# A change to a kernel

A Trainium2 kernel in raw Bass. Each change is traced through the code before it is run; then its result is given, and at the end why.

## The inputs

From the reference program:

~~~python
kernel_name = 'mk_decoder_preln_d4_seqx_r4_7c845e'
~~~

The reference program's inputs, by name, type and shape:

~~~text
x: float32 [16, 128, 256]
ctx_1024: float32 [16, 128, 256]
mask_BxS2_bf1: bool [16, 128]
mask_BxSxS2_bk0: bool [16, 128, 128]
L0_attn_Wq: float32 [256, 256]
L0_attn_Wk: float32 [256, 256]
L0_attn_Wv: float32 [256, 256]
L0_attn_Wp: float32 [256, 256]
L0_attn_bp: float32 [256]
L0_xattn_Wq: float32 [256, 256]
L0_xattn_bq: float32 [256]
L0_xattn_Wk: float32 [256, 256]
L0_xattn_bk: float32 [256]
L0_xattn_Wv: float32 [256, 256]
L0_xattn_bv: float32 [256]
L0_xattn_Wo: float32 [256, 256]
L0_xattn_bo: float32 [256]
L0_ffn_router_w: float32 [8, 256]
L0_ffn_w_gate: float32 [8, 512, 256]
L0_ffn_w_up: float32 [8, 512, 256]
L0_ffn_w_down: float32 [8, 256, 512]
L1_attn_qkv_w: float32 [768, 256]
L1_attn_o_w: float32 [256, 256]
L1_attn_norm1_w: float32 [256]
L1_attn_norm2_w: float32 [256]
L1_attn_in_w: float32 [64, 256]
L1_attn_out_w: float32 [256, 64]
L1_attn_A_log: float32 [64, 16]
L1_attn_Bp_w: float32 [16, 64]
L1_attn_Cp_w: float32 [16, 64]
L1_attn_dt_w: float32 [64, 64]
L1_attn_dt_b: float32 [64]
L1_attn_gate_w: float32 [64, 256]
L1_xattn_Wq: float32 [256, 256]
L1_xattn_Wkv: float32 [512, 256]
L1_xattn_Wo: float32 [256, 256]
L1_xattn_nbias: float32 [1]
L1_ffn_shared_gate: float32 [512, 256]
L1_ffn_shared_up: float32 [512, 256]
L1_ffn_shared_down: float32 [256, 512]
L1_ffn_gate_w: float32 [8, 256, 512]
L1_ffn_up_w: float32 [8, 256, 512]
L1_ffn_down_w: float32 [8, 512, 256]
L1_ffn_router_w: float32 [8, 256]
L1_ffn_routing_bias: float32 [8]
L2_attn_Wq: float32 [256, 1024]
L2_attn_Wk: float32 [256, 1024]
L2_attn_Wv: float32 [256, 1024]
L2_attn_Wo: float32 [1024, 256]
L2_attn_bo: float32 [256]
L2_ffn_W1: float32 [256, 1024]
L2_ffn_b1: float32 [1024]
L2_ffn_quantum_phases: float32 [1024]
L2_ffn_quantum_weights_real: float32 [1024]
L2_ffn_quantum_weights_imag: float32 [1024]
L2_ffn_W2: float32 [1024, 256]
L2_ffn_b2: float32 [256]
L3_attn_Wq: float32 [256, 256]
L3_attn_bq: float32 [256]
L3_attn_Wk: float32 [2, 256, 256]
L3_attn_bk: float32 [2, 256]
L3_attn_Wv: float32 [2, 256, 256]
L3_attn_bv: float32 [2, 256]
L3_attn_Wo: float32 [256, 256]
L3_attn_bo: float32 [256]
L3_attn_ln_g: float32 [256]
L3_attn_ln_b: float32 [256]
L3_xattn_Wq: float32 [256, 1024]
L3_xattn_Wk: float32 [256, 1024]
L3_xattn_Wv: float32 [256, 1024]
L3_xattn_Wk_ip: float32 [256, 1024]
L3_xattn_Wv_ip: float32 [256, 1024]
L3_xattn_Wk_ap: float32 [256, 1024]
L3_xattn_Wv_ap: float32 [256, 1024]
L3_xattn_Wo: float32 [1024, 256]
L3_xattn_bo: float32 [256]
L3_xattn_rel_k: float32 [33, 64]
L3_xattn_rel_v: float32 [33, 64]
L3_xattn_alpha: float32 []
L3_xattn_beta: float32 []
L3_ffn_W1: float32 [1024, 256]
L3_ffn_b1: float32 [1024]
L3_ffn_W2: float32 [256, 1024]
L3_ffn_b2: float32 [256]
~~~

## The kernel

This version passes the check below. Parts that the changes do not touch are left out, as marked.

~~~python
from contextlib import ExitStack
import numpy as np
import concourse.bass as bass
from concourse import mybir
ALU = mybir.AluOpType
ACT = mybir.ActivationFunctionType
AX = mybir.AxisListType
F32 = mybir.dt.float32
BF16 = mybir.dt.bfloat16
F32R = mybir.dt.float32r
U8 = mybir.dt.uint8
U32 = mybir.dt.uint32
P = 128
NB = 16
D = 256
DC = D // P
H = 16
HD = D // H
HC = H // DC
GB = 4
NG = NB // GB
GT = GB * P
# ... lines 23 to 25 left out
        self.eng, self.sem, self.n, self.base = eng, sem, 0, None
    def sig(self, ins):
        self.n += 1
        ins.then_inc(self.sem, 1)
        return ins
    def wait(self):
        self.eng.wait_ge(self.sem, self.n if self.base is None else self.base + self.n)
    def do(self, ins):
        self.sig(ins)
        self.wait()
    def enter(self, var, per, start=0):
        self.before, self.per, self.n = self.n, per, 0
# ... lines 38 to 47 left out
    def sb(self, name, shape, dt=F32):
        return self.ctx.enter_context(self.nc.sbuf_tensor(f"{self.tag}_{name}", shape, dt))
    def ps(self, name, shape, dt=F32):
        return self.ctx.enter_context(self.nc.psum_tensor(f"{self.tag}_{name}", shape, dt))
    def sem(self, name):
        self.sems.append(self.nc.alloc_semaphore(name=f"{self.tag}_{name}"))
        return self.sems[-1]
# ... lines 55 to 63 left out
def all_row_stats(nc, dve, step, G, st6, batches=range(NB), rows=None):
    rows = G.x if rows is None else rows
    for b in batches:
        ins = nc.vector.bn_stats(out=st6[:, b * 6:(b + 1) * 6], in_=rows[:, b * D:(b + 1) * D])
    step.do(ins)
    for b in batches:
        ins = nc.vector.bn_aggr(out=G.mv[:, b * 2:b * 2 + 2], in_=st6[:, b * 6:(b + 1) * 6])
# ... lines 71 to 94 left out
    G.ready[tag] = L
    G.ahead = G.ahead + L.loads
# ... lines 97 to 100 left out
        held, G.held = G.held[::-1], []
        R.close(*held)
def means(G):
    return G.mv[:, :].rearrange("p (b k) -> p k b", k=2)[:, 0, :]
def variances(G):
    return G.mv[:, :].rearrange("p (b k) -> p k b", k=2)[:, 1, :]
def setup(nc, G, A):
    R = Region(nc, "setup")
    s_load, s_step, s_pool, s_zero = [R.sem(f"x{g}_loaded") for g in range(NG)], R.sem("dve_step"), R.sem("pool_step"), R.sem("zeros_ready")
# ... lines 110 to 112 left out
    def _(sp):
        for g in range(NG):
            sp.dma_start(G.x[:, g * GB * D:(g + 1) * GB * D].rearrange("p (b d) -> p b d", b=GB),
                         A["x"][g * GB:(g + 1) * GB].rearrange("b p d -> p b d")).then_inc(s_load[g], 16)
        for dst, src, sem in G.ahead:
# ... lines 118 to 124 stand in the diff
    def _(pool):
        step = Step(pool, s_pool)
        nc.gpsimd.memset(G.zeros[:, :], 0.0).then_inc(s_zero, 1)
        step.sig(nc.gpsimd.memset(G.ident[:, :], 0.0))
        step.sig(nc.gpsimd.memset(G.triu[:, :], 1.0))
# ... lines 130 to 133 left out
        step.sig(nc.gpsimd.affine_select(out=G.ident[:, :], in_=G.ident[:, :], compare_op=ALU.not_equal, fill=1.0,
                                         base=0, pattern=[[-1, P]], channel_multiplier=1))
        step.sig(nc.gpsimd.affine_select(out=G.triu[:, :], in_=G.triu[:, :], compare_op=ALU.is_ge, fill=0.0,
                                         base=0, pattern=[[1, P]], channel_multiplier=-1))
        step.sig(nc.gpsimd.affine_select(out=G.neg_upper[:, :], in_=G.neg_upper[:, :], compare_op=ALU.is_ge,
                                         fill=-1e30, base=0, pattern=[[-1, P]], channel_multiplier=1))
        step.do(nc.gpsimd.affine_select(out=G.headmask[:, :], in_=G.headmask[:, :], compare_op=ALU.is_ge, fill=0.0,
                                        base=0, pattern=[[-HD, HC]], channel_multiplier=1))
        step.do(nc.gpsimd.affine_select(out=G.headmask[:, :], in_=G.headmask[:, :], compare_op=ALU.is_ge, fill=0.0,
                                        base=HD - 1, pattern=[[HD, HC]], channel_multiplier=-1))
# ... lines 144 to 146 left out
        step = Step(dve, s_step)
# ... lines 148 to 152 left out
    R = Region(nc, "finish")
# ... lines 154 to 165 left out
def transposed_attention(nc, G, A, tag, kind, w, cross=False, out_bias=False):
    relu2 = kind == "relu2"
    early = tag in G.ready
    L = G.ready.pop(tag) if early else attention_loads(nc, G, A, tag)
# ... lines 170 to 174 left out
    G.ahead = []
    R = Region(nc, tag)
    rstd, std, nmr = R.sb("rstd", [P, NB]), R.sb("std", [P, NB]), R.sb("minus_mean", [P, NB])
    st6 = R.sb("st6", [P, 6 * NB])
    mask2, ones2, den_eps = R.sb("mask2", [P, 2]), R.sb("ones2", [P, 64]), R.sb("den_eps", [P, 1])
    xn, xnT = ([R.sb(f"{n}{i}", [P, D]) for i in range(2)] for n in ("xn", "xnT"))
    qk, bd = ([R.sb(f"{n}{i}", [P, 2 * D]) for i in range(2)] for n in ("qk", "bd"))
    V = [R.sb(f"V{i}", [P, 2 * D]) for i in range(4)]
# ... lines 183 to 198 left out
    o_done, den_ready, oT_ready, y_done, biased, x_ready = (R.sem(n) for n in (
        "o_done", "den_ready", "oT_ready", "y_done", "x_biased", "x_ready"))
# ... lines 201 to 208 left out
        for dst, src, sem in loads:
# ... lines 210 to 213 left out
    def _(pool):
        step = Step(pool, p_step)
# ... lines 216 to 235 left out
        def mask_b(b):
            pool.wait_ge(pb_raw, b + 1)
            half = PTb[b % 2][:, :].rearrange("p (h t) -> p h t", h=8)
            nc.gpsimd.tensor_tensor(half, half, G.triu[:, :].unsqueeze(1).to_broadcast([P, 8, P]), ALU.mult).then_inc(pb_ready, 1)
# ... lines 240 to 252 left out
    def _(pe):
# ... lines 254 to 293 left out
        def weigh_values(b):
# ... lines 295 to 299 left out
            for part in range(2):
                for c in range(DC):
                    for e in range(2):
                        for r in range(4):
                            h = 8 * c + 2 * r + e
                            pos = heads(c, r) + e
                            PT = PTa[b % 2] if r < 2 else PTb[b % 2]
# ... lines 307 to 331 left out
    def _(act):
# ... lines 333 to 369 left out
        def square(b, half):
            act.wait_ge((pa_raw, pb_raw)[half], b + 1)
            PT = (PTa, PTb)[half][b % 2][:, :]
# ... lines 373 to 396 left out
    def _(dve):
        step = Step(dve, s_step)
        def normalise(b):
            if b >= 2:
                dve.wait_ge(xt_done, b - 1)
            nc.vector.tensor_scalar(xn[b % 2][:, :], G.x[:, b * D:(b + 1) * D], G.mv[:, b * 2:b * 2 + 1], rstd[:, b:b + 1],
                                    ALU.subtract, ALU.mult).then_inc(xn_ready, 1)
# ... lines 404 to 406 left out
        nc.vector.scalar_tensor_tensor(nmr[:, :], means(G), -1.0, rstd[:, :], ALU.mult, ALU.mult).then_inc(rstd_ready, 1)
# ... lines 408 to 422 left out
        def take_scores(b, half):
# ... lines 424 to 431 left out
            else:
                nc.vector.tensor_tensor(P3, S3, G.triu[:, :].unsqueeze(1).to_broadcast([P, 8, P]), ALU.mult).then_inc(pa_ready, 1)
# ... lines 434 to 470 left out
def softmax_attention(nc, G, A, tag, kind, w, normed="layer", cross=False, biased=False, out_bias=False, saved=None, ahead=()):
    masked = kind == "masked"
    early = tag in G.ready
    L = G.ready.pop(tag) if early else attention_loads(nc, G, A, tag[:3])
    wq, wk, wv, wo = (L.t[n] for n in ("Wq", "Wk", "Wv", "Wo"))
    loads, loaded, NL = ([] if early else L.loads) + G.ahead, L.loaded, L.count()
    G.ahead = []
# ... lines 478 to 480 left out
        G.ahead = []
    R = Region(nc, tag)
    st6 = R.sb("st6", [P, 6 * NB])
    mask2 = R.sb("mask2", [P, 2])
    xn, xnT, oT = ([R.sb(f"{n}{i}", [P, D]) for i in range(2)] for n in ("xn", "xnT", "oT"))
    qk, bd = ([R.sb(f"{n}{i}", [P, 2 * D]) for i in range(2)] for n in ("qk", "bd"))
    NV = 5
    V = [R.sb(f"V{i}", [P, 2 * D]) for i in range(NV)]
    Pn, PT = ([R.sb(f"{n}{i}", [P, H * P]) for i in range(2)] for n in ("Pn", "PT"))
    nmx, den, rden = ([R.sb(f"{n}{i}", [P, H]) for i in range(2)] for n in ("nmx", "den", "rden"))
    if normed == "layer":
        rstd, std = R.sb("rstd", [P, NB]), R.sb("std", [P, NB])
    else:
        nw, std, rstd = L.t["norm"], R.sb("std", [P, NB]), R.sb("rstd", [P, NB])
# ... lines 495 to 504 left out
    zeroed, masks_ready, std_ready, weights_ready = (R.sem(n) for n in ("values_zeroed", "masks_ready", "std_ready", "weights_ready"))
# ... lines 506 to 510 left out
    o_done, oT_ready, y_done, x_biased, x_ready = (R.sem(n) for n in ("o_done", "oT_ready", "y_done", "x_biased", "x_ready"))
# ... lines 512 to 518 left out
        for dst, src, sem in loads:
# ... lines 520 to 522 left out
    def _(pool):
        step = Step(pool, p_step)
        for i in range(NV):
            nc.gpsimd.memset(V[i][:, :], 0.0).then_inc(zeroed, 1)
# ... lines 527 to 556 left out
    def _(pe):
        pe.wait_ge(loaded, NL)
        pe.wait_ge(zeroed, NV)
# ... lines 560 to 725 left out
    def _(dve):
        step = Step(dve, s_step)
        step.do(nc.vector.tensor_reduce(mask2[:, :], two_heads(G), AX.X, ALU.add))
        step.do(nc.vector.tensor_scalar(mask2[:, :], mask2[:, :], scale, None, ALU.mult))
        def normalise_layer(b):
            dve.wait_ge(saved_ready, b // GB + 1)
            xb = G.x[:, b * D:(b + 1) * D]
            nc.vector.tensor_scalar(xb, xb, G.mv[:, b * 2:b * 2 + 1], rstd[:, b:b + 1], ALU.subtract, ALU.mult).then_inc(layer_ready, 1)
        def normalise(b):
# ... lines 735 to 737 left out
            if normed == "layer":
                nc.vector.tensor_scalar(xn[b % 2][:, :], xb, G.mv[:, b * 2:b * 2 + 1], rstd[:, b:b + 1],
                                        ALU.subtract, ALU.mult).then_inc(xn_ready, 1)
            else:
                dve.wait_ge(layer_ready, b + 1)
                nc.vector.tensor_scalar(xn[b % 2][:, :], xb, G.rrms[:, b:b + 1], None, ALU.mult).then_inc(xn_ready, 1)
# ... lines 744 to 747 left out
        if normed == "rms":
            step.do(nc.vector.tensor_tensor(ms[:, :], variances(G), rstd[:, :], ALU.mult))
            nc.vector.tensor_tensor(ms[:, :], ms[:, :], rstd[:, :], ALU.mult).then_inc(ms_ready, 1)
# ... lines 751 to 757 left out
        dve.wait_ge(zeroed, NV)
# ... lines 759 to 795 left out
        def maxima(b, r):
            dve.wait_ge(s_done, b + 1)
            nc.vector.tensor_reduce(nmx[b % 2][:, 4 * r:4 * r + 4], psS[:, r * 512:(r + 1) * 512].rearrange("p (h k) -> p h k", h=4),
                                    AX.X, ALU.max, negate=True).then_inc(max_ready, 1)
# ... lines 800 to 863 left out
def normalised_transpose(nc, G, tag, xT, router=None, logits=None, router_bias=None, loads=(), loaded=None):
    T, NPAIR, NBUF = NB * P, NB // 2, 4
    R = Region(nc, tag)
    rstd, std = R.sb("rstd", [P, NB]), R.sb("std", [P, NB])
    xn = [R.sb(f"xn{i}", [P, 2 * D]) for i in range(NBUF)]
    psX = [R.ps(f"psX{i}", [P, 512]) for i in range(NBUF)]
# ... lines 870 to 878 left out
    def _(sp):
# ... lines 880 to 883 left out
        for dst, src, *own in loads:
            sp.dma_start(dst, src).then_inc(own[0] if own else loaded, 16)
# ... lines 886 to 888 left out
    def _(dve):
        dve.wait_ge(std_ready, 1)
        nc.vector.reciprocal(rstd[:, :], std[:, :]).then_inc(rstd_ready, 1)
# ... lines 892 to 931 left out
    def _(act):
        nc.scalar.activation(std[:, :], variances(G), ACT.Sqrt, bias=G.neg1e5[:, 0:1]).then_inc(std_ready, 1)
        for n in range(NPAIR):
            act.wait_ge(xt_done, n + 1)
            nc.scalar.activation(xT[:, :].rearrange("p (c n) -> p c n", c=DC)[:, :, n * 2 * P:(n + 1) * 2 * P],
                                 psX[n % NBUF][:, :].rearrange("p (c t) -> p c t", c=DC), ACT.Copy).then_inc(xT_ready, 1)
    R.close()
SEG = (77, 16, 35)
# ... lines 940 to 942 left out
IN3 = H * 64
SEG_ROWS = [sum(SEG[:s]) * NB for s in range(3)]
KEY_UNITS = [(s, j) for s in range(3) for j in range(IN3 // P)]
VALUE_TILES = [(s, r0, min(P, NB * SEG[s] - r0)) for s in range(3) for r0 in range(0, NB * SEG[s], P)]
E, F = 8, 512
FC = F // P
WE = 2 * DC * F + FC * D
NT = (2 * NB * P - E) // P + E
def experts(nc, G, A, tag, softmax_router, shared, keys=False, values=()):
    NS = NB if shared else 0
    n_experts = E + (1 if shared else 0)
# ... lines 954 to 960 stand in the diff
    rb = R.sb("rb", [P, E]) if tag + "_rbias" in A else None
    rstd, std = R.sb("rstd", [P, NB]), R.sb("std", [P, NB])
    prob, t1, t2, oh1, oh2, hot, slot, first, counts = (R.sb(n, [P, NB * E]) for n in (
        "prob", "t1", "t2", "oh1", "oh2", "hot", "slot", "first", "counts"))
    m1, m2, key, w1, w2, s1, s2 = (R.sb(n, [P, NB]) for n in ("m1", "m2", "key", "w1", "w2", "s1", "s2"))
    row1, row2 = R.sb("row1", [P, NB], U32), R.sb("row2", [P, NB], U32)
    order, tiles, ends, base = (R.sb(n, [P, E]) for n in ("order", "tiles", "ends", "base"))
    cum, full, past_end = R.sb("cum", [P, 64]), R.sb("full", [P, E * NB]), R.sb("past_end", [P, NT * (E - 1)])
# ... lines 969 to 1006 stand in the diff
        vw_loaded, vv_done, vv_taken = (R.sem(n) for n in ("value_weights_loaded", "values_done", "values_taken"))
        vv_stored = [R.sem(f"values{i}_stored") for i in range(2)]
    block = R.block()
    NR = 16 * (2 if rb is not None else 1)
    NALL = NS + NT
    @block.sync
    def _(sp):
# ... lines 1014 to 1016 left out
        if keys:
            for s, n in enumerate(("", "_ip", "_ap")):
                sp.dma_start(wk[s][:, :], A["l3x_Wk" + n]).then_inc(kw_loaded, 16)
        if shared:
            sp.dma_start(W[:, E * WE:(E + 1) * WE], A[tag + "_w"][E]).then_inc(shared_loaded, 16)
        for e in range(E):
            sp.dma_start(W[:, e * WE:(e + 1) * WE], A[tag + "_w"][e]).then_inc(w_loaded, 16)
        def store_keys(n):
            sp.wait_ge(kk_taken, (n + 1) * HU)
            half = G.KD[n // 2].rearrange("p (b h m) -> p b h m", b=GB, h=2)[:, :, n % 2, :]
            sp.dma_start(half, halves[n].rearrange("p (b m) -> p b m", b=GB)).then_inc(kk_stored[n % 2], 16)
        def load_values():
            sp.dma_start(ck[:, :], A["ctx_packed"]).then_inc(vw_loaded, 16)
            for g in values:
                sp.dma_start(wv[g], A["l3x_Wv" + ("", "_ip", "_ap")[g]]).then_inc(vw_loaded, 16)
# ... lines 1032 to 1043 stand in the diff
        if values and not keys:
# ... lines 1045 to 1057 stand in the diff
            for i in range(2):
                sp.wait_ge(kk_stored[i], 16 * NG)
        if values:
            for n, (s, r0, m) in enumerate(value_tiles):
                sp.wait_ge(vv_taken, 2 * (n + 1))
                sp.dma_start(G.VD[SEG_ROWS[s] + r0:SEG_ROWS[s] + r0 + m, :], Vs[n % 2][0:m, :]).then_inc(vv_stored[n % 2], 16)
            for i in range(2):
                sp.wait_ge(vv_stored[i], 16 * ((len(value_tiles) + 1 - i) // 2))
        sp.wait_ge(r_loaded, NR)
        sp.wait_ge(w_loaded, 16 * E)
        if shared:
# ... lines 1069 to 1076 stand in the diff
            nc.gpsimd.memset(order[:, e:e + 1], float(E - e)).then_inc(const_ready, 1)
        nc.gpsimd.memset(onesf[:, :], 1.0).then_inc(const_ready, 1)
# ... lines 1079 to 1099 stand in the diff
        pe.wait_ge(const_ready, E + 3)
        def xT_of(b, c):
            o = (b % NXT) * D + c * P
            return xT[:, o:o + P]
        def transpose_x(b):
            pe.wait_ge(xn_ready, b + 1)
# ... lines 1106 to 1112 stand in the diff
            for c in range(DC):
                ins = nc.tensor.matmul(psR[:, b * E:(b + 1) * E], xT_of(b, c), rw[:, c * E:(c + 1) * E], start=(c == 0), stop=(c == DC - 1))
            ins.then_inc(r_done, 1)
# ... lines 1116 to 1120 left out
        def count():
            pe.wait_ge(chosen, 1)
            nc.tensor.matmul(psC[:, 0:NB * E], G.triu[:, :], hot[:, :], start=True, stop=True)
            nc.tensor.matmul(psC[:, NB * E:2 * NB * E], onesf[:, :], hot[:, :], start=True, stop=True).then_inc(c_done, 1)
        def transpose_rows(k):
            pe.wait_ge(x_loaded[k % NX], 16 * (k // NX + 1))
# ... lines 1127 to 1130 left out
            ins.then_inc(xt2_done, 1)
# ... lines 1132 to 1137 left out
        def gate(n):
            if n >= NS:
                pe.wait_ge(XT_ready, n - NS + 1)
# ... lines 1141 to 1158 left out
        def down(n):
            pe.wait_ge(hT_ready, n + 1)
            if n >= 1:
                pe.wait_ge(y_ready if n - 1 >= NS else x_ready, n - NS if n - 1 >= NS else n)
# ... lines 1163 to 1189 left out
        if keys:
            for n in range(8, EARLY * HU):
                key_unit(n)
            pe.wait_ge(kk_taken, EARLY * HU)
# ... lines 1194 to 1210 left out
        def banks_free():
            pe.wait_ge(sg_ready, NALL)
            pe.wait_ge(h_ready, NALL)
            pe.wait_ge(hT_ready, NALL)
            pe.wait_ge(XT_ready, NT)
            pe.wait_ge(y_ready, NT)
# ... lines 1217 to 1233 left out
    def _(act):
        nc.scalar.activation(std[:, :], variances(G), ACT.Sqrt, bias=G.neg1e5[:, 0:1]).then_inc(std_ready, 1)
        for b in range(NB):
# ... lines 1237 to 1239 left out
            nc.scalar.activation(xT[:, (b % NXT) * D:(b % NXT + 1) * D], psX[b % 2][:, 0:D], ACT.Copy).then_inc(xT_ready, 1)
# ... lines 1241 to 1252 left out
        def take_rows(k):
            act.wait_ge(xt2_done, k + 1)
            if k >= 2:
                act.wait_ge(u_done, NS + k - 1)
            nc.scalar.activation(XT[k % 2][:, :], psX[k % 2][:, 0:D], ACT.Copy).then_inc(XT_ready, 1)
# ... lines 1258 to 1270 left out
        if keys:
            act.wait_ge(kk_stored[1], 16 * EARLY // 2)
# ... lines 1273 to 1279 left out
        if keys:
            act.wait_ge(y_done, NALL)
            for n in range(EARLY * HU, len(units)):
                take_keys(n)
        if values:
            act.wait_ge(y_done, NALL)
# ... lines 1286 to 1292 left out
    def _(dve):
        step = Step(dve, s_step)
# ... lines 1295 to 1299 left out
        def wide(t):
            return t[:, :].unsqueeze(2).to_broadcast(wide3)
        step.do(nc.vector.memset(cum[:, :], 1.0))
        step.do(nc.vector.tensor_tensor_scan(which[:, :], cum[:, 0:NT], cum[:, 0:NT], -1.0, ALU.mult, ALU.add))
# ... lines 1304 to 1311 stand in the diff
        p3 = by_token(prob)
        if rb is not None:
            step.do(nc.vector.tensor_tensor(p3, logits, rb[:, :].unsqueeze(1).to_broadcast(wide3), ALU.add))
            logits = p3
        if softmax_router:
            step.do(nc.vector.tensor_reduce(m1[:, :], logits, AX.X, ALU.max))
            nc.vector.tensor_tensor(p3, logits, wide(m1), ALU.subtract).then_inc(shifted, 1)
# ... lines 1319 to 1321 left out
        def best(src, mx, hot_):
            tmp = by_token(t1)
            step.do(nc.vector.tensor_reduce(mx[:, :], src, AX.X, ALU.max))
            step.do(nc.vector.tensor_tensor(tmp, src, wide(mx), ALU.is_equal))
            step.do(nc.vector.tensor_tensor(tmp, tmp, order[:, :].unsqueeze(1).to_broadcast(wide3), ALU.mult))
            step.do(nc.vector.tensor_reduce(key[:, :], tmp, AX.X, ALU.max))
# ... lines 1328 to 1365 left out
        step.do(nc.vector.tensor_reduce(which[:, :], past3, AX.X, ALU.add))
        step.do(nc.vector.tensor_scalar(which[:, :], which[:, :], float(WE), None, ALU.mult))
        nc.vector.tensor_copy(offset[:, :], which[:, :]).then_inc(offset_ready, 1)
# ... lines 1369 to 1374 left out
        def take_y(n):
            dve.wait_ge(y_done, n + 1)
            if n < NS:
                xb = G.x[:, n * D:(n + 1) * D]
                nc.vector.tensor_tensor(xb, xb, psY[:, 0:D], ALU.add).then_inc(x_ready, 1)
            else:
                k = n - NS
# ... lines 1382 to 1388 stand in the diff
            elif n == 0:
                product(0)
# ... lines 1391 to 1402 stand in the diff
        step.do(nc.vector.bn_stats(out=st6[:, b * 6:(b + 1) * 6], in_=G.x[:, b * D:(b + 1) * D]))
        for b in range(NB):
            step.sig(nc.vector.bn_aggr(out=G.mv[:, b * 2:b * 2 + 2], in_=st6[:, b * 6:(b + 1) * 6]))
# ... lines 1406 to 1413 left out
def selective_scan(nc, G, A, saved):
# ... lines 1415 to 1417 left out
    L = G.ready.pop("scan")
    inw, gatew, dtw, dtb, outw, alog, nw, bdB, bdC = (L.t[n] for n in ("in", "gate", "dtw", "dtb", "out", "Alog", "norm", "B", "C"))
    loaded, NL = L.loaded, L.count()
# ... lines 1421 to 1426 stand in the diff
    xn, hT, zg, u = ([R.sb(f"{n}{i}", [P, size]) for i in range(2)] for n, size in (
        ("xn", 2 * D), ("hT", 2 * D), ("zg", 2 * P), ("u", ST * P)))
# ... lines 1429 to 1433 left out
    psX, psZ, psY0, psY1 = (R.ps(n, [P, 512]) for n in ("psX", "psZ", "psY0", "psY1"))
# ... lines 1435 to 1437 left out
    zeroed, aexp_ready, am_ready, ms_ready, root_ready, rrms_ready = (R.sem(n) for n in (
        "zeroed", "aexp_ready", "am_ready", "mean_square_ready", "root_ready", "rrms_ready"))
    xn_ready, xT_done, hT_ready, z_done, z_ready, gate_exp, dt_done, v_ready, abs_ready, exp_ready, log_ready = (R.sem(n) for n in (
        "xn_ready", "xT_done", "hT_ready", "z_done", "z_ready", "gate_exp", "dt_done", "v_ready", "abs_ready", "exp_ready", "log_ready"))
    b_done, u_ready, c_done, scanned, weighted, sum_done, yT_ready, y_done, x_ready = (R.sem(n) for n in (
        "b_done", "u_ready", "c_done", "scanned", "weighted", "sum_done", "yT_ready", "y_done", "x_ready"))
# ... lines 1444 to 1450 left out
        return half(t, h).rearrange("p (s t) -> p s t", s=HS)
    @block.sync
# ... lines 1453 to 1458 stand in the diff
        step = Step(pool, p_step)
        nc.gpsimd.memset(ab[:, :], 0.0).then_inc(zeroed, 1)
        nc.gpsimd.memset(ones[:, :], 1.0).then_inc(zeroed, 1)
        pool.wait_ge(zeroed, 2)
        pool.wait_ge(am_ready, 1)
        for p in range(NP2):
# ... lines 1465 to 1470 left out
            step.do(nc.gpsimd.tensor_tensor(ab3, dt[p % 2][:, 1:].unsqueeze(1).to_broadcast([P, HS, P - 1]),
                                            Am[:, HS:].unsqueeze(2).to_broadcast([P, HS, P - 1]), ALU.mult))
            nc.gpsimd.tensor_tensor(ab3, ab3, ones[:, :].unsqueeze(1).to_broadcast([P, HS, P - 1]), ALU.add).then_inc(abar_pool, 1)
# ... lines 1474 to 1543 left out
    def _(act):
# ... lines 1545 to 1557 left out
        for p in range(NP2):
# ... lines 1559 to 1583 left out
            if p == 0:
                act.wait_ge(am_ready, 1)
                act.wait_ge(zeroed, 2)
# ... lines 1587 to 1593 left out
        step = Step(dve, s_step)
# ... lines 1595 to 1667 left out
    R = Region(nc, "l1a")
# ... lines 1669 to 1672 left out
def wide_attention(nc, G, A):
    W = 64
    IN = H * W
# ... lines 1676 to 1678 left out
    R = Region(nc, "l2a")
# ... lines 1680 to 1683 left out
    xn = [R.sb(f"xn{i}", [P, 2 * D]) for i in range(2)]
    xh, xl = ([R.sb(f"{n}{i}", [P, DC * T2], F32R) for i in range(2)] for n in ("x_high", "x_low"))
    qk = [R.sb(f"qk{i}", [P, IC * 2 * T2]) for i in range(2)]
    V = [R.sb(f"V{i}", [P, IN]) for i in range(2)]
# ... lines 1688 to 1690 left out
    rstd, std, st6 = R.sb("rstd", [P, NB]), R.sb("std", [P, NB]), R.sb("st6", [P, 6 * NB])
# ... lines 1692 to 1698 left out
    v_done, v_taken, o_done, oh_ready, ol_ready, y_done, x_ready = (R.sem(n) for n in (
        "v_done", "v_taken", "o_done", "o_high_ready", "o_low_ready", "y_done", "x_ready"))
# ... lines 1701 to 1851 left out
    def _(act):
# ... lines 1853 to 1870 left out
        def exps(b, u):
            act.wait_ge(shifted, 2 * b + u + 1)
            part = Pn[b % 2][:, u * 1024:(u + 1) * 1024]
            nc.scalar.activation(part, part, ACT.Exp, scale=W ** -0.5).then_inc(e_ready, 1)
# ... lines 1875 to 1907 left out
    def _(dve):
        step = Step(dve, s_step)
# ... lines 1910 to 1918 left out
        def rest_of_w(i):
            dve.wait_ge(high_ready, i + 1)
            nc.vector.tensor_tensor(low[names[i]][:, :], wf[i % 2][:, :], high[names[i]][:, :], ALU.subtract).then_inc(low_ready, 1)
        def rest_of_x(p):
# ... lines 1923 to 1926 left out
            nc.vector.tensor_tensor(xl[p % 2][:, :], psB[0][:, :], xh[p % 2][:, :], ALU.subtract).then_inc(xl_ready, 1)
# ... lines 1928 to 1931 left out
        def shift(b, u):
# ... lines 1933 to 1938 left out
            nc.vector.tensor_tensor(Pn[b % 2][:, u * 1024:(u + 1) * 1024].rearrange("p (h t) -> p h t", h=8), S3,
                                    m.unsqueeze(2).to_broadcast([P, 8, P]), ALU.subtract).then_inc(shifted, 1)
# ... lines 1941 to 1996 left out
def memory_attention_and_ffn(nc, G, A):
    SCALE = 0.4 * 0.6
    F = 1024
# ... lines 2000 to 2003 left out
    R = Region(nc, "l2xf")
    ctx = R.sb("ctx", [P, NB * D])
    w1, w2, b2 = R.sb("w1", [P, DC * F]), R.sb("w2", [P, FC * D]), R.sb("b2", [P, D])
# ... lines 2007 to 2010 left out
    xn, xT, Pn, PT = ring("xn", 2, 2 * D), ring("xT", 2, DC * T2), ring("Pn", 2, T2), ring("PT", 2, T2)
# ... lines 2012 to 2015 left out
    std, rstd, om, ostd = R.sb("std", [P, NB]), R.sb("rstd", [P, NB]), R.sb("om", [P, 2 * NB]), R.sb("ostd", [P, NB])
# ... lines 2017 to 2028 left out
    up_done, t_ready, k_ready, f_ready, sin_ready, q_ready, a_ready, y_done, x_ready = (R.sem(n) for n in (
        "up_done", "turns_ready", "rounded", "f_ready", "sin_ready", "q_ready", "act_ready", "y_done", "x_ready"))
# ... lines 2031 to 2052 left out
        for dst, src, sem in G.ahead:
# ... lines 2054 to 2230 left out
        step = Step(dve, s_step)
# ... lines 2232 to 2353 left out
    R = Region(nc, "l3a")
    R.w, R.bias3, R.bias_v = R.sb("w", [P, DC * 5 * D]), R.sb("bias3", [3, 3 * D]), R.sb("bias_v", [P, 2 * D])
    R.wo, R.bo, R.g, R.bt = R.sb("wo", [P, DC * D]), R.sb("bo", [P, D]), R.sb("ln_g", [P, DC]), R.sb("ln_b", [P, DC])
    R.loaded = R.sem("weights_loaded")
    R.loads = [(t[:, :], A["l3a_" + n], R.loaded) for t, n in (
        (R.w, "w"), (R.bias3, "bias3"), (R.bias_v, "bias_v"), (R.wo, "Wo"), (R.bo, "bo"), (R.g, "g"), (R.bt, "b"))]
    R.part = [R.sb(f"part{i}", [3, 3 * D]) for i in range(3)]
    R.partb, R.b3, R.diag = R.sb("partb", [3, 3 * D], BF16), R.sb("b3", [3, 3 * D], BF16), R.sb("diag", [P, P])
    G.l3a, G.ahead = R, R.loads
def add_identity(nc, G, dve, step, i):
    R = G.l3a
# ... lines 2365 to 2370 left out
    R = G.l3a
# ... lines 2372 to 2375 left out
    R = G.l3a
# ... lines 2377 to 2385 left out
def kernel_attention(nc, G, A):
    NH3 = 3 * H
    STATE_SCALE = 1.0 / P ** 2
    R = G.l3a
    w, bias3, bias_v, wo, bo, g, bt = R.w, R.bias3, R.bias_v, R.wo, R.bo, R.g, R.bt
    B = Region(nc, "l3a_b")
    def ring(name, n, cols, dt=F32):
        return [B.sb(f"{name}{i}", [P, cols], dt) for i in range(n)]
    xn, xnT, Fq, V, sq, fn = ring("xn", 3, D), ring("xnT", 2, D), ring("F", 4, 3 * D), ring("V", 5, 2 * D), ring("sq", 2, 3 * D), ring("fn", 2, 3 * D)
    qT, s1, OUT, on, oT = ring("qT", 2, D), ring("s1", 2, D), ring("out", 4, D), ring("on", 2, D), ring("oT", 2, D)
    s0, diag, b3 = B.sb("s0", [P, D]), R.diag, R.b3
    ss = B.sb("ss", [P, NB * NH3])
    std, rstd, om, ostd = B.sb("std", [P, NB]), B.sb("rstd", [P, NB]), B.sb("om", [P, 2 * NB]), B.sb("ostd", [P, NB])
# ... lines 2399 to 2406 left out
    o_done, out_ready, stat_ready, ostd_ready, on_ready, ont_done, oT_ready, y_done, x_ready = (B.sem(n) for n in (
        "o_done", "out_ready", "out_stats_ready", "out_std_ready", "on_ready", "onT_done", "oT_ready", "y_done", "x_ready"))
# ... lines 2409 to 2559 left out
        step = Step(dve, s_step)
# ... lines 2561 to 2648 left out
    R = Region(nc, "l3f_w")
    R.w1q, R.wext, R.wtop, R.sw, R.isw = R.sb("w1q", [P, 2048], BF16), R.sb("wext", [P, 2]), R.sb("wtop", [P, 2]), R.sb("sw", [P, 2]), R.sb("isw", [P, 2])
    R.w = [G.ctxT[:, i * 2048:(i + 1) * 2048] for i in range(2)]
    R.w2q = G.ctxT[:, 0:1024].bitcast(BF16)
    R.loaded, R.wext_ready, R.wtop_ready, R.sw_ready, R.step = (R.sem(n) for n in (
        "loaded", "ranges_ready", "tops_ready", "scales_ready", "pool_step"))
    G.l3f = R
def quantised_ffn(nc, G, A):
    F = 1024
    FC = F // P
    T = NB * P
# ... lines 2660 to 2662 left out
    S = G.l3f
    R = Region(nc, "l3f")
# ... lines 2665 to 2668 left out
    xn = [R.sb(f"xn{i}", [P, 2 * D]) for i in range(2)]
    xr = [R.sb(f"xr{i}", [P, 2 * D]) for i in range(3)]
    std, rstd, big, small = (R.sb(n, [P, NB]) for n in ("std", "rstd", "biggest", "smallest"))
# ... lines 2672 to 2675 left out
    psX, psH, psE, psY = banks[0:2], banks[2:6], banks[6:8], (banks[0:4], banks[4:8])
# ... lines 2677 to 2684 left out
    scaled_by_act, scaled_by_pool, clipped, y_done, x_ready, x_biased = (R.sem(n) for n in (
        "scaled_by_act", "scaled_by_pool", "clipped", "y_done", "x_ready", "x_biased"))
# ... lines 2687 to 2693 left out
        sem = table[n % FC]
# ... lines 2695 to 2845 left out
    def _(dve):
        step = Step(dve, s_step)
# ... lines 2848 to 2853 left out
        for extreme, whole in ((G.xmax, big), (G.xmin, small)):
# ... lines 2855 to 2859 left out
        for whole in (big, small):
# ... lines 2861 to 2927 left out
        def round_h(n):
            dve.wait_ge(clipped, n + 1)
            past(dve, y_done, n // FC - 1)
            nc.vector.tensor_scalar(q8(n), h(n), MAGIC, None, ALU.subtract).then_inc(by_dve, 1)
# ... lines 2932 to 2950 left out
    G.finished = True
def stream_attention(nc, G, A):
    W, IN, T = 64, 1024, NB * P
    IC, HH = IN // P, H // 2
    GB, NG, GT = 8, NB // 8, 8 * P
    xT = G.ctxT
    quantised_weights(nc, G, A)
    S = G.l3f
    R = Region(nc, "l3x")
# ... lines 2960 to 2968 left out
    K, V = [R.sb(f"K{i}", [P, IN]) for i in range(2)], [R.sb(f"V{i}", [P, IN]) for i in range(2)]
# ... lines 2970 to 2982 left out
    t_done, pt_taken, pv_done, ot_taken, w_done, w_taken, y_done, x_ready = (R.sem(n) for n in (
        "pT_done", "pT_taken", "pv_done", "o_taken", "relv_done", "relv_taken", "y_done", "x_ready"))
# ... lines 2985 to 3001 left out
    def _(sp):
        for b in range(NB):
# ... lines 3004 to 3009 left out
            for s in range(3):
                r0 = SEG_ROWS[s] + b * SEG[s]
                sp.dma_start(V[i][SEG0[s]:SEG0[s] + SEG[s], :], G.VD[r0:r0 + SEG[s], :]).then_inc(v_loaded[i], 16)
            if b == GB + 2:
                sp.wait_ge(q_done, 2 * IC * NG)
# ... lines 3015 to 3141 left out
    def _(act):
        act.wait_ge(small_loaded, 48)
        nc.scalar.activation(gates[:, :], gates[:, :], ACT.Tanh).then_inc(gate_ready, 1)
        def exps(g, u):
            n = g * UN + u
            act.wait_ge(shifted, 3 * (n + 1))
            nc.scalar.activation(Pn[n % NP][:, :], Pn[n % NP][:, :], ACT.Exp, scale=W ** -0.5).then_inc(e_ready, 1)
# ... lines 3149 to 3171 left out
    def _(pool):
# ... lines 3173 to 3182 left out
        step = Step(pool, S.step)
        pool.wait_ge(S.wext_ready, 2)
        nc.gpsimd.partition_all_reduce(S.wtop[:, :], S.wext[:, :], P, bass.bass_isa.ReduceOp.max).then_inc(S.wtop_ready, 1)
# ... lines 3186 to 3195 left out
    def _(dve):
        step = Step(dve, s_step)
# ... lines 3198 to 3208 left out
        def subtract(g, u):
# ... lines 3210 to 3217 left out
        def factors(g, u):
# ... lines 3219 to 3222 left out
            for s in range(3):
                nc.vector.tensor_reduce(den[n % 2][:, s * HH:(s + 1) * HH], seg(Pn[n % NP][:, :], s), AX.X, ALU.add).then_inc(den_ready, 1)
            dve.wait_ge(den_ready, 3 * (n + 1))
            step.do(nc.vector.reciprocal(den[n % 2][:, :], den[n % 2][:, :]))
            nc.vector.tensor_tensor(fac[n % 3][:, :].rearrange("p (s h) -> p s h", s=3), den[n % 2][:, :].rearrange("p (s h) -> p s h", s=3),
                                    gate3[:, :].unsqueeze(2).to_broadcast([P, 3, HH]), ALU.mult).then_inc(f_ready, 1)
# ... lines 3229 to 3234 left out
        for g in range(NG):
            take_rel(dve, nc.vector.tensor_copy, g, 1, r1_taken)
            for it in range(-2, UN):
# ... lines 3238 to 3247 left out
                if g == NG - 1 and it in (8, 10):
                    i = (it - 8) // 2
                    dve.wait_ge(S.loaded, 32)
                    nc.vector.tensor_reduce(S.wext[:, i:i + 1], S.w[i], AX.X, ALU.max, apply_absolute_value=True).then_inc(S.wext_ready, 1)
# ... lines 3252 to 3282 left out
    G.ranged = NB
# ... lines 3284 to 3306 left out
    I = {n: np.asarray(a) for n, a in I.items()}
# ... lines 3308 to 3368 left out
def row(a):
# ... lines 3370 to 3397 left out
def program(nc, A):
    G = Shared()
    with ExitStack() as ctx:
        def sb(name, shape, dt=F32):
            return ctx.enter_context(nc.sbuf_tensor(name, shape, dt))
        G.x = sb("x", [P, NB * D])
        G.mv, G.rrms = sb("mean_var", [P, 2 * NB]), sb("rrms", [P, NB])
        G.ctxT = sb("ctxT", [P, DC * NB * P])
        G.ident, G.identb = sb("ident", [P, P]), sb("identb", [P, P], BF16)
        G.triu, G.neg_upper = sb("triu", [P, P]), sb("neg_upper", [P, P], BF16)
        G.headmask = sb("headmask", [P, HC])
        G.neg1e5 = sb("ln_eps", [P, 1])
        G.halves = sb("halves", [P, 1])
# ... lines 3411 to 3419 stand in the diff
        G.context_loaded = nc.alloc_semaphore(name="context_loaded")
        G.ready, G.held, G.ahead = {}, [], []
# ... lines 3422 to 3429 left out
def kernel(**inputs):
# ... lines 3431 to 3434 left out
    A = {n: nc.dram_tensor(f"in_{n}", a.shape, mybir.dt.from_np(a.dtype), kind="ExternalInput").ap()
# ... lines 3436 to 3440 left out
~~~

## The check

Each version is built for the chip and then run in the instruction-level simulator with its race detector on. The run must end, and the outputs must be finite and agree with the reference within bounds. A version can fail by a data race, a semaphore race, a deadlock, NaN or inf, wrong values, a read of memory that it has not written, or a refusal by the build. The simulator fills memory that was never written with NaN and refuses most reads of bytes that still belong to an earlier tile.

## Change 1, to the kernel above

~~~diff
--- before.py
+++ after.py
@@ -118,7 +118,7 @@
             sp.dma_start(dst, src).then_inc(sem, 16)
         sp.dma_start(G.ctxT[:, :], A["ctxT"]).then_inc(G.context_loaded, 16)
         sp.wait_ge(s_zero, 1)
-        sp.dma_start(G.XS.rearrange("(t p) d -> p t d", p=P), G.zeros[:, :].unsqueeze(1).to_broadcast([P, NT, D])).then_inc(G.xs_zeroed, 16)
+        sp.dma_start(G.XS.rearrange("(t p) d -> p t d", p=P), G.zeros[:, :].unsqueeze(1).to_broadcast([P, NT, D + 1])).then_inc(G.xs_zeroed, 16)
         if not G.ahead:
             sp.wait_ge(G.context_loaded, 16)
     @block.gpsimd
@@ -954,7 +954,9 @@
     TK = NB * P
     R = Region(nc, tag)
     W = R.sb("W", [P, n_experts * WE])
-    xn = R.sb("xn", [P, NB * D])
+    D1 = D + 1
+    xn = R.sb("xn", [P, NB * D1])
+    ids = xn[:, :].rearrange("p (b d) -> p b d", d=D1)[:, :, D]
     NXT = NB if shared else 2
     xT = R.sb("xT", [P, NXT * D])
     rw = R.sb("rw", [P, DC * E])
@@ -969,38 +971,40 @@
     which, offset = R.sb("which", [P, NT]), R.sb("offset", [P, NT], mybir.dt.int32)
     onesf = R.sb("ones", [P, P])
     st6 = R.sb("st6", [P, 6 * NB])
-    NX, NY, NG2 = 4, 4, 4
-    rows_in_out = R.sb("rows_in_out", [P, (NX + NY) * D])
-    X, Y = ([rows_in_out[:, (k * NX + i) * D:(k * NX + i + 1) * D] for i in range(n)] for k, n in ((0, NX), (1, NY)))
+    NX, NY = 4, 4
+    rows_in_out = R.sb("rows_in_out", [P, NX * D1 + NY * D])
+    X = [rows_in_out[:, i * D1:(i + 1) * D1] for i in range(NX)]
+    Y = [rows_in_out[:, NX * D1 + i * D:NX * D1 + (i + 1) * D] for i in range(NY)]
+    dest, spare, below = R.sb("dest", [P, NT], U32), R.sb("spare", [P, NT]), R.sb("below", [P, 1])
+    results = W[:, 2 * NB * D * (2 if keys else 1):2 * NB * D * (3 if keys else 2)]
     XT = [R.sb(f"XT{i}", [P, D]) for i in range(2)]
     work = R.sb("work", [P, 4 * F])
     sg, h = ([work[:, (2 * k + i) * F:(2 * k + i + 1) * F] for i in range(2)] for k in range(2))
     hT = [R.sb(f"hT{i}", [P, F]) for i in range(2)]
-    Y1, Y2 = X, Y
     psG, psU, psH, psY = (R.ps(n, [P, 512]) for n in ("psG", "psU", "psH", "psY"))
     psX, psR, psC = [R.ps(f"psX{i}", [P, 512]) for i in range(2)], R.ps("psR", [P, 512]), R.ps("psC", [P, 512])
     r_loaded, w_loaded, shared_loaded = R.sem("router_loaded"), R.sem("weights_loaded"), R.sem("shared_weights_loaded")
     std_ready, xn_ready, xt_done, xT_ready, r_done = (R.sem(n) for n in ("std_ready", "xn_ready", "xT_done", "xT_ready", "router_done"))
     const_ready, shifted, e_ready, chosen, c_done, rows_ready, offset_ready = (R.sem(n) for n in (
         "constants_ready", "logits_shifted", "prob_ready", "chosen", "counts_done", "rows_ready", "offsets_ready"))
-    scattered = R.sem("rows_scattered")
+    scattered, ids_ready, second_ids, dest_ready = [R.sem(f"rows_scattered{i}") for i in range(2)], R.sem("ids_ready"), R.sem("second_ids_ready"), R.sem("destinations_ready")
     x_loaded = [R.sem(f"X{i}_loaded") for i in range(NX)]
     xt2_done, XT_ready = R.sem("XT_done"), R.sem("XT_ready")
     g_done, sg_ready, u_done, h_ready, ht_done, hT_ready, y_done, y_ready, x_ready = (R.sem(n) for n in (
         "gate_done", "silu_ready", "up_done", "h_ready", "hT_done", "hT_ready", "y_done", "y_ready", "x_ready"))
     y_stored = [R.sem(f"Y{i}_stored") for i in range(NY)]
-    gathered = [R.sem(f"Y12_{i}_gathered") for i in range(NG2)]
+    fetched = [R.sem(f"results{g}_fetched") for g in range(NG)]
     s_step = R.sem("dve_step")
     if keys:
         wk = [R.sb(f"wk{s}", [P, DC * IN3]) for s in range(3)]
         HU, EARLY = len(KEY_UNITS) // 2, 2 * (NG - 1)
-        halves = [(rows_in_out[:, :], work[:, :])[n % 2] if n < EARLY else W[:, (n - EARLY) * GB * IN3 // 2:(n - EARLY + 1) * GB * IN3 // 2]
+        halves = [(rows_in_out[:, 0:GB * IN3 // 2], work[:, :])[n % 2] if n < EARLY else W[:, (n - EARLY) * GB * IN3 // 2:(n - EARLY + 1) * GB * IN3 // 2]
                   for n in range(2 * NG)]
         units = [(n, s, j) for n in range(2 * NG) for s, j in KEY_UNITS if j // (IN3 // P // 2) == n % 2]
         kw_loaded, kk_done, kk_taken = R.sem("key_weights_loaded"), R.sem("keys_done"), R.sem("keys_taken")
         kk_stored = [R.sem(f"keys{i}_stored") for i in range(2)]
     if values:
-        ck = W[:, GB * IN3:2 * GB * IN3] if keys else xn
+        ck = W[:, GB * IN3:2 * GB * IN3] if keys else xn[:, 0:NB * D]
         wv = {g: W[:, 2 * GB * IN3:2 * GB * IN3 + DC * IN3] if keys else xT[:, g * DC * IN3:(g + 1) * DC * IN3] for g in values}
         Vs = [W[:, (3 * keys * GB + i) * IN3:(3 * keys * GB + i + 1) * IN3] for i in range(2)]
         value_tiles = [t for t in VALUE_TILES if t[0] in values]
@@ -1032,12 +1036,14 @@
         if keys:
             for n in range(EARLY):
                 store_keys(n)
-        sp.wait_ge(scattered, 16 * 2 * NB)
+        for i in range(2):
+            sp.wait_ge(scattered[i], 16 * NB)
         if keys:
             sp.wait_ge(kk_stored[0], 16 * EARLY // 2)
         def load(k):
             if k >= NX:
                 sp.wait_ge(xt2_done, k - NX + 1)
+                sp.wait_ge(dest_ready, k - NX + 1)
             sp.dma_start(X[k % NX][:, :], G.XS[k * P:(k + 1) * P, :]).then_inc(x_loaded[k % NX], 16)
         for k in range(NX):
             load(k)
@@ -1045,13 +1051,11 @@
             sp.wait_ge(xt_done, NB)
             sp.wait_ge(u_done, NS)
             load_values()
-        for k in range(NT):
-            sp.wait_ge(y_ready, k + 1)
-            sp.dma_start(G.YS[k * P:(k + 1) * P, :], Y[k % NY][:, :]).then_inc(y_stored[k % NY], 16)
-            if k + NX < NT:
-                load(k + NX)
+        for k in range(NX, NT):
+            load(k)
         if keys:
             if values:
+                sp.wait_ge(y_ready, NT)
                 load_values()
             for n in range(EARLY, 2 * NG):
                 store_keys(n)
@@ -1069,8 +1073,8 @@
             sp.wait_ge(shared_loaded, 16)
         for i in range(NX):
             sp.wait_ge(x_loaded[i], 16 * len(range(i, NT, NX)))
-        for i in range(NY):
-            sp.wait_ge(y_stored[i], 16 * len(range(i, NT, NY)))
+        for g in range(NG):
+            sp.wait_ge(fetched[g], 32)
     @block.gpsimd
     def _(pool):
         for e in range(E):
@@ -1079,21 +1083,34 @@
         nc.gpsimd.memset(first[:, :], 1.0).then_inc(const_ready, 1)
         pool.wait_ge(const_ready, E + 2)
         nc.gpsimd.memset(first[:, :].rearrange("p (e b) -> p e b", e=E)[:, :, 0:1], 0.0).then_inc(const_ready, 1)
-        pool.wait_ge(G.xs_zeroed, 16)
+        pool.wait_ge(G.xs_zeroed, 16 * G.zeroed)
         pool.wait_ge(rows_ready, 1)
-        for b in range(NB):
-            for row in (row1, row2):
-                nc.gpsimd.indirect_dma_start(G.XS[:, :], bass.IndirectOffsetOnAxis(row[:, b:b + 1], 0), xn[:, b * D:(b + 1) * D], None)\
-                    .then_inc(scattered, 16)
-        pool.wait_ge(xt2_done, NT)
+        pool.wait_ge(ids_ready, 1)
+        def scatter(row, half):
+            for b in range(half * NB // 2, (half + 1) * NB // 2):
+                nc.gpsimd.indirect_dma_start(G.XS[:, :], bass.IndirectOffsetOnAxis(row[:, b:b + 1], 0), xn[:, b * D1:(b + 1) * D1], None)\
+                    .then_inc(scattered[half], 16)
+        scatter(row1, 0)
+        scatter(row1, 1)
+        for half in range(2):
+            pool.wait_ge(scattered[half], 16 * NB // 2)
+            own = ids[:, half * NB // 2:(half + 1) * NB // 2]
+            nc.gpsimd.tensor_scalar(own, own, float(TK), 1.0, ALU.add, ALU.mult).then_inc(second_ids, 1)
+            pool.wait_ge(second_ids, half + 1)
+            scatter(row2, half)
+        for k in range(NT):
+            pool.wait_ge(y_ready, k + 1)
+            pool.wait_ge(dest_ready, k + 1)
+            nc.gpsimd.indirect_dma_start(G.YT[:, :], bass.IndirectOffsetOnAxis(dest[:, k:k + 1], 0), Y[k % NY][:, :], None)\
+                .then_inc(y_stored[k % NY], 16)
         for i in range(NY):
             pool.wait_ge(y_stored[i], 16 * len(range(i, NT, NY)))
-        for b in range(NB):
-            if b >= NG2:
-                pool.wait_ge(x_ready, NS + 2 * (b - NG2 + 1))
-            for row, Yg in ((row1, Y1), (row2, Y2)):
-                nc.gpsimd.indirect_dma_start(Yg[b % NG2][:, :], None, G.YS[:, :], bass.IndirectOffsetOnAxis(row[:, b:b + 1], 0))\
-                    .then_inc(gathered[b % NG2], 16)
+        for g in range(NG):
+            for i in range(2):
+                r0 = 1 + i * TK + g * GT
+                o = (2 * g + i) * GB * D
+                nc.gpsimd.dma_start(results[:, o:o + GB * D].rearrange("p (b d) -> p b d", d=D),
+                                    G.YT[r0:r0 + GT, :].rearrange("(b p) d -> p b d", p=P)).then_inc(fetched[g], 16)
     @block.tensor
     def _(pe):
         pe.wait_ge(r_loaded, NR)
@@ -1106,7 +1123,7 @@
             if b >= 2:
                 pe.wait_ge(xT_ready, b - 1)
             for c in range(DC):
-                ins = nc.tensor.transpose(psX[b % 2][:, c * P:(c + 1) * P], xn[:, b * D + c * P:b * D + (c + 1) * P], G.ident[:, :])
+                ins = nc.tensor.transpose(psX[b % 2][:, c * P:(c + 1) * P], xn[:, b * D1 + c * P:b * D1 + (c + 1) * P], G.ident[:, :])
             ins.then_inc(xt_done, 1)
         def route(b):
             pe.wait_ge(xT_ready, b + 1)
@@ -1304,8 +1321,14 @@
         dve.wait_ge(std_ready, 1)
         step.do(nc.vector.reciprocal(rstd[:, :], std[:, :]))
         for b in range(NB):
-            nc.vector.tensor_scalar(xn[:, b * D:(b + 1) * D], G.x[:, b * D:(b + 1) * D], G.mv[:, 2 * b:2 * b + 1], rstd[:, b:b + 1],
+            nc.vector.tensor_scalar(xn[:, b * D1:b * D1 + D], G.x[:, b * D:(b + 1) * D], G.mv[:, 2 * b:2 * b + 1], rstd[:, b:b + 1],
                                     ALU.subtract, ALU.mult).then_inc(xn_ready, 1)
+        step.sig(nc.vector.tensor_reduce(below[:, :], G.triu[:, :], AX.X, ALU.add))
+        step.do(nc.vector.tensor_scalar(key[:, :], which[:, 0:NB], float(P), float(P + 1), ALU.mult, ALU.add))
+        step.do(nc.vector.tensor_scalar(spare[:, :], which[:, :], float(P), float(2 * TK + P + 1), ALU.mult, ALU.add))
+        step.do(nc.vector.tensor_scalar(spare[:, :], spare[:, :], below[:, 0:1], None, ALU.subtract))
+        nc.vector.tensor_scalar(ids, key[:, :], below[:, 0:1], None, ALU.subtract).then_inc(ids_ready, 1)
+        dve.wait_ge(ids_ready, 1)
         dve.wait_ge(const_ready, E + 3)
         dve.wait_ge(r_done, NB)
         logits = psR[:, 0:NB * E].rearrange("p (b e) -> p b e", e=E)
@@ -1382,7 +1405,16 @@
                 if k >= NY:
                     dve.wait_ge(y_stored[k % NY], 16 * (k // NY))
                 nc.vector.tensor_copy(Y[k % NY][:, :], psY[:, 0:D]).then_inc(y_ready, 1)
+        def destinations(k):
+            dve.wait_ge(x_loaded[k % NX], 16 * (k // NX + 1))
+            own = X[k % NX][:, D:D1]
+            step.do(nc.vector.tensor_scalar(spare[:, k:k + 1], own, 0.0, spare[:, k:k + 1], ALU.is_equal, ALU.mult))
+            nc.vector.tensor_tensor(dest[:, k:k + 1], spare[:, k:k + 1], own, ALU.add).then_inc(dest_ready, 1)
+        for k in range(max(0, 2 - NS)):
+            destinations(k)
         for n in range(NALL + 1):
+            if NS <= n + 2 < NALL:
+                destinations(n + 2 - NS)
             if n >= 1 and n < NALL:
                 product(n)
                 take_y(n - 1)
@@ -1391,12 +1423,14 @@
             else:
                 take_y(n - 1)
         for b in range(NB):
-            dve.wait_ge(gathered[b % NG2], 32 * (b // NG2 + 1))
+            g, t = divmod(b, GB)
+            dve.wait_ge(fetched[g], 32)
             xb = G.x[:, b * D:(b + 1) * D]
-            for i, (w, Yg) in enumerate(((w1, Y1), (w2, Y2))):
+            for i, w in enumerate((w1, w2)):
+                y = results[:, ((2 * g + i) * GB + t) * D:((2 * g + i) * GB + t + 1) * D]
                 if NS + 2 * b + i > 0:
                     dve.wait_ge(x_ready, NS + 2 * b + i)
-                nc.vector.scalar_tensor_tensor(xb, Yg[b % NG2][:, :], w[:, b:b + 1], xb, ALU.mult, ALU.add).then_inc(x_ready, 1)
+                nc.vector.scalar_tensor_tensor(xb, y, w[:, b:b + 1], xb, ALU.mult, ALU.add).then_inc(x_ready, 1)
             if b >= 1:
                 step.sig(nc.vector.bn_stats(out=st6[:, (b - 1) * 6:b * 6], in_=G.x[:, (b - 1) * D:b * D]))
         dve.wait_ge(x_ready, NS + 2 * NB)
@@ -1421,6 +1455,7 @@
     if G.next == "l1x":
         load_early(nc, G, "l1x", attention_loads(nc, G, A, "l1x"))
     loads, G.ahead = G.ahead, []
+    G.zeroed += 1
     R = Region(nc, "scan")
     Am = R.sb("Am", [P, ST])
     ms, rt, eps = R.sb("ms", [P, NB]), R.sb("rt", [P, NB]), R.sb("eps", [P, 1])
@@ -1453,6 +1488,7 @@
     def _(sp):
         for dst, src, sem in loads:
             sp.dma_start(dst, src).then_inc(sem, 16)
+        sp.dma_start(G.XS.rearrange("(t p) d -> p t d", p=P), G.zeros[:, :].unsqueeze(1).to_broadcast([P, NT, D + 1])).then_inc(G.xs_zeroed, 16)
         sp.wait_ge(loaded, NL)
     @block.gpsimd
     def _(pool):
@@ -3411,9 +3447,9 @@
         G.pad = sb("pad", [1, 16])
         G.xmax, G.xmin, G.ranged, G.finished = sb("token_max", [P, NB]), sb("token_min", [P, NB]), 0, False
         G.ones_row = sb("ones_row", [1, P])
-        G.zeros = sb("zeros", [P, D])
-        G.XS = nc.dram_tensor("rows_by_expert", (NT * P, D), F32, kind="Internal").ap()
-        G.YS = nc.dram_tensor("results_by_expert", (NT * P, D), F32, kind="Internal").ap()
+        G.zeros, G.zeroed = sb("zeros", [P, D + 1]), 1
+        G.XS = nc.dram_tensor("rows_by_expert", (NT * P, D + 1), F32, kind="Internal").ap()
+        G.YT = nc.dram_tensor("results_by_token", (1 + 2 * NB * P + NT * P, D), F32, kind="Internal").ap()
         G.xs_zeroed = nc.alloc_semaphore(name="xs_zeroed")
         G.KD = nc.dram_tensor("keys", (4, P, 4 * H * 64), F32, kind="Internal").ap()
         G.VD = nc.dram_tensor("values", (NB * P, H * 64), F32, kind="Internal").ap()
~~~

### Trace

1. Hunks in order.
 - Setup: the XS zero DMA widens to D+1 = 257 columns.
 - experts: `xn` becomes 16·257 = 4112 columns, with an id column per block (`ids`).
 - Buffers: `X` is 257 wide and `Y` 256, in `rows_in_out` of 2052 columns; `dest`, `spare`, `below` are new; `results` is a window of `W`; semaphores `scattered[2]`, `ids_ready`, `second_ids`, `dest_ready`, `fetched[4]`.
 - `halves` and `ck` are re-sliced.
 - sync: two scatter waits, loads gated also by `dest_ready`, stores of YS removed, end waits changed.
 - pool: scatter with ids, scatter of Y into YT, plain fetch into `results`.
 - PE: stride D1. DVE: ids, `destinations`, combine from `results`.
 - scan: XS is zeroed again and `G.zeroed` rises. program: new XS and YT shapes.

2. Constants. NT = 4088//128 + 8 = 39; TK = 2048. YT has 1 + 4096 + 4992 = 9089 rows. WE = 3072, so W has 24576 columns, or 27648 when shared.

3. Are the ids right? The scan starts at -1 and adds 1, so `which` = 0, 1, 2…; `key` = 128b + 129. `triu[p, j]` is 1 for j ≥ p, so `below` = 128 − p, and `ids` = 128b + p + 1, that is 1..2048. After `own + TK` they are 2049..4096. `spare` = 128k + 4097 + p, at most 38·128 + 4097 + 127 = 9088, the last row. All are exact in fp32 and no two are equal.

4. DVE read-after-write there. The Trainium skill's VectorE page says that program order does not make such a read safe. `below` is signalled by `step.sig`; the next `step.do` waits the cumulative count, so it covers `below`. `key` and `spare` are each waited. `which` came from a `step.do` scan. `key` is later rewritten by `best`, after `dve.wait_ge(ids_ready, 1)`.

5. Scatter order. Each `row1` half issues 8 DMAs, 128 on `scattered[half]`; no other increment exists until `pool.wait_ge(scattered[half], 16 * NB // 2)` passes. Only then is the id column rewritten, and `pool.wait_ge(second_ids, half + 1)` precedes the second scatter. Totals reach 256 each, which is what sync waits. PE transposes read `b * D1 + c * P`, up to column 255 of a block, so the id column at 256 is never shared with them.

6. Padding rows. Their id must be 0. Could old ids survive from an earlier call? The scan zeroes XS again and pool waits `16 * G.zeroed`. The setup DMA and the scan DMA would overlap only if no expert call stood between; the call order in `program` is left out. A counter that rises in the scan fits one expert call before it and one after, with waits of 16 and 32. The first call's XS loads are waited on by its sync stream (`x_loaded` at the end). Whether `R.block()` ends with a barrier is not printed.

7. Does `destinations` cover every k? NS = 16: the prefix is empty, n = 14 gives k = 0, n = 52 gives k = 38 (NALL = 55). NS = 0: the prefix gives 0 and 1, n = 0 gives 2, n = 36 gives 38. Each k once.

8. Could it deadlock? At n, k = n + 2 − NS. `load(k)` needs `xt2_done` ≥ k − 3, that is the transpose of tile n − 2, and `dest_ready` ≥ k − 3. Tile n − 2 had its y taken in iteration n − 1, so its transpose is over; dest_ready stands at k. For shared with values, sync holds after loads 0..3 on `u_done` ≥ 16; DVE reaches `destinations(4)` at n = 18, after product(15) at n = 15, so that is met already. At NS = 0, `destinations(0)` waits the first loads, which follow the scatter and the early key stores; rows and offsets are signalled before. The early key work on act and PE is partly left out; the printed DVE lines give it nothing to wait for here.

9. X reuse: the next load waits both PE (`xt2_done`) and DVE (`dest_ready`), so the id is read first. `spare` in `destinations` passes through `step.do` before the add. `dest` is U32, as `row1` is. An immediate with one `[P, 1]` fp32 scalar and fp32 SBUF inputs is legal on VectorE.

10. Y reuse: pool issues scatter k after `y_ready` k + 1 and `dest_ready` k + 1; DVE refills Y[0] for k = 4 after `y_stored[0]` ≥ 16. Destination rows are unique, so the skill's DMA warning on repeated scatter indices does not apply. The four tiles in flight touch disjoint rows.

11. Fetch. Pool first waits 160, 160, 160 and 144 on `y_stored`, so YT is complete. For g = 3, i = 1, r0 = 1 + 2048 + 1536 = 3585, through row 4096. Every token owns two slots, so rows 1..4096 are all written. The DMA layout `(b p) d -> p b d` agrees with id = 128b + p + 1. DVE waits `fetched[g]` at 32, the sum of both DMAs, not a partial count.

12. Does `results` collide inside W? No keys: columns 8192..16384, and Vs is 0..2048. Keys: 16384..24576, against halves 0..4096, ck 4096..8192, wv 8192..10240 and Vs 12288..14336. PE reads of the expert weights in W are over, since `y_ready` 39 follows the last down. The implicit `y_ready` wait that the removed store loop gave `load_values` in the keys branch is put back by `sp.wait_ge(y_ready, NT)`.

13. `ck = xn[:, 0:NB * D]` is loaded after both scatter waits and `xt_done`, so xn is free. Early `halves` use `rows_in_out[:, 0:2048]`, still inside 2052; X loads wait `kk_stored[0]`, and Y writes come later.

14. Space, shared case, in bytes: W 110592, xn 16448, xT 16384, rw, rb, std and rstd 224, nine maps 4608, small rows 704, cum, full and past_end 1860, which and offset 312, ones 512, st6 384, rows_in_out 8208, dest, spare and below 316, XT 2048, work 8192, hT 4096: 174888. Persistent: 36268. Sum 211156 against about 208 KiB; rounding of odd sizes costs under 200. Keys without shared is about 2 KiB smaller. Tiles kept from other regions are not printed, but growth is under 0.5 KiB.

15. Combine: i = 0 uses w1 with ids from `row1`, i = 1 uses w2 with the +TK ids, matching. The x_ready chain is unchanged.

16. No fault is found. The riskiest access is the fetch into W, closed by pool's `y_stored` waits after `y_ready`; the remaining doubts are the roughly 1.8 KiB margin and the unprinted call order. The forecast is a pass.

Verdict before the run: it passes the check (chance of passing: 82 in 100).

### Result

The version passed the check. It also gave the right result on a Trainium2 chip.

## Why change 1 passed

A near version failed with a data race:

~~~text
RaceCondition: Single-core race (core 0)
WRITE(results_by_token) without proper synchronization with prior op WRITE(results_by_token) that updates l0f_Y3_stored to 80, but this WRITE only waited on l0f_Y3_stored >= 64. Both are SDMA packets (numbered per (queue, engine) ring, over the whole run, in the order their producers registered them): prior is packets on SWDGE queue 0 (qPoolDynamic) engines 8,9,10,11,12,13,14,15 (#51 on engine 0); current is packets on SWDGE queue 0 (qPoolDynamic) engines 0,1,2,3,4,5,6,7,8,9,10,11,12,13,14,15 (#54 on engine 0): the two DMAs spray these bytes over their engines differently (or the simulator doe [cut]
[cut]
~~~

From that version to this one:

~~~diff
--- before.py
+++ after.py
@@ -976,5 +976,5 @@
     X = [rows_in_out[:, i * D1:(i + 1) * D1] for i in range(NX)]
     Y = [rows_in_out[:, NX * D1 + i * D:NX * D1 + (i + 1) * D] for i in range(NY)]
-    dest, below = R.sb("dest", [P, NT], U32), R.sb("below", [P, 1])
+    dest, spare, below = R.sb("dest", [P, NT], U32), R.sb("spare", [P, NT]), R.sb("below", [P, 1])
     results = W[:, 2 * NB * D * (2 if keys else 1):2 * NB * D * (3 if keys else 2)]
     XT = [R.sb(f"XT{i}", [P, D]) for i in range(2)]
@@ -1326,4 +1326,6 @@
         step.sig(nc.vector.tensor_reduce(below[:, :], G.triu[:, :], AX.X, ALU.add))
         step.do(nc.vector.tensor_scalar(key[:, :], which[:, 0:NB], float(P), float(P + 1), ALU.mult, ALU.add))
+        step.do(nc.vector.tensor_scalar(spare[:, :], which[:, :], float(P), float(2 * TK + P + 1), ALU.mult, ALU.add))
+        step.do(nc.vector.tensor_scalar(spare[:, :], spare[:, :], below[:, 0:1], None, ALU.subtract))
         nc.vector.tensor_scalar(ids, key[:, :], below[:, 0:1], None, ALU.subtract).then_inc(ids_ready, 1)
         dve.wait_ge(ids_ready, 1)
@@ -1406,5 +1408,7 @@
         def destinations(k):
             dve.wait_ge(x_loaded[k % NX], 16 * (k // NX + 1))
-            nc.vector.tensor_copy(dest[:, k:k + 1], X[k % NX][:, D:D1]).then_inc(dest_ready, 1)
+            own = X[k % NX][:, D:D1]
+            step.do(nc.vector.tensor_scalar(spare[:, k:k + 1], own, 0.0, spare[:, k:k + 1], ALU.is_equal, ALU.mult))
+            nc.vector.tensor_tensor(dest[:, k:k + 1], spare[:, k:k + 1], own, ALU.add).then_inc(dest_ready, 1)
         for k in range(max(0, 2 - NS)):
             destinations(k)
@@ -3446,5 +3450,5 @@
         G.zeros, G.zeroed = sb("zeros", [P, D + 1]), 1
         G.XS = nc.dram_tensor("rows_by_expert", (NT * P, D + 1), F32, kind="Internal").ap()
-        G.YT = nc.dram_tensor("results_by_token", (1 + 2 * NB * P, D), F32, kind="Internal").ap()
+        G.YT = nc.dram_tensor("results_by_token", (1 + 2 * NB * P + NT * P, D), F32, kind="Internal").ap()
         G.xs_zeroed = nc.alloc_semaphore(name="xs_zeroed")
         G.KD = nc.dram_tensor("keys", (4, P, 4 * H * 64), F32, kind="Internal").ap()
~~~

The fragile place is where padding rows send their results. XS is zeroed, so a padding slot carries id 0, and the near version copied the id straight into `dest`: every padding row of every tile went to YT row 0.

Pool issues one scatter per tile and does not wait for the previous one; only Y buffer reuse, through DVE's `y_stored[k % NY]` wait, orders tiles four apart. The message shows this: the prior write takes `l0f_Y3_stored` to 80, the fifth store of Y3, which is k = 19. The later write had only Y3 >= 64 behind it, so it is one of k = 20 to 22, likely 22. Tile 23 would have needed 80. The message names the buffer, not the row; row 0 follows from the differing lines.

Here `own, 0.0, spare[:, k:k + 1], ALU.is_equal, ALU.mult` selects 128k + 4097 + p when the id is 0 and 0 otherwise, and the add restores real ids 1 to 4096. All rows differ, up to 9088, and YT has 9089 rows. The skill's DMA page says nothing orders DMAs across the 16 engines, so distinct rows are the protection. The fetch reads only rows 1 to 4096; the near version's effect on a chip was not run.

The trace in hindsight. The forecast was right. Steps 3 and 10 decided it: step 3 gives `spare` = 128k + 4097 + p with "no two are equal", and step 10 notes that up to four tiles are in flight, the very overlap in the near version's message. The recount agrees: NT 39, the last row 9088, fetch rows 1 to 4096, and 174888 + 36268 = 211156 bytes, which is about 1,600 below about 212,800.

Step 6 rested on the call order in `program`, which is left out, and on an unprinted barrier; step 8 left early key work on act and PE partly unseen; step 14 could not see tiles kept from other regions. The pass settles these for the run made: the space fitted and no deadlock or zeroing race was reported.

To carry over. When a change turns linear stores into indirect scatters with several in flight, check where padding rows go: destinations must be distinct from one scatter in flight to another, or a completion wait must separate them.
